# Rework of the layer's pair schedule: where the k chunks are issued, which PSUM bank each product uses, and the order of moves and middle work on ScalarE and VectorE

A Trainium2 kernel in raw Bass, reviewed for correctness before it was run.

## The reference

~~~python
import numpy as np
import jax
import jax.numpy as jnp
def _softmax(x, axis=-1):
    return jax.nn.softmax(x, axis=axis)
def _gelu(x):
    return jax.nn.gelu(x, approximate=True)
def _silu(x):
    return jax.nn.silu(x)
def _sigmoid(x):
    return jax.nn.sigmoid(x)
def _layernorm(x, axis=-1, eps=1e-05):
    m = jnp.mean(x, axis=axis, keepdims=True)
    v = jnp.var(x, axis=axis, keepdims=True)
    return (x - m) / jnp.sqrt(v + eps)
def _scatter_add(tgt, idx, src, axis=0):
    return tgt.at[idx].add(src)
def _segment_sum(src, seg, n):
    return jax.ops.segment_sum(src, seg, n)
kernel_name = 'mk_lm_tower_d1_tok_ids1024_r4_e821d6'
def setup_inputs(seed: int=0):
    np.random.seed(seed)
    _w = jnp.asarray
    def _rec_inputs():
        import jax
        import jax.numpy as jnp
        _rk = jax.random.key(seed)
        x = jax.random.randint(jax.random.fold_in(_rk, 1), (8, 512), 0, 2048, jnp.int32)
        return x
    x = _rec_inputs()
    def _L0_tok_setup():
        import jax, jax.numpy as jnp
        import numpy as np
        CODEBOOK_SIZE = 2048
        CODEBOOK_DIM = 256
        HIDDEN_DIM = 1024
        OUT_DIM = 256
        B, M = (32, 144)
        key = jax.random.key(seed)
        k_idx, k_cb, k_w1, k_w2 = jax.random.split(key, 4)
        index = jax.random.randint(k_idx, (B, M), 0, CODEBOOK_SIZE, dtype=jnp.int32)
        codebook = CODEBOOK_DIM ** 0.5 * jax.random.normal(k_cb, (CODEBOOK_SIZE, CODEBOOK_DIM), dtype=jnp.float32)
        s1 = 1.0 / np.sqrt(CODEBOOK_DIM)
        s2 = 1.0 / np.sqrt(HIDDEN_DIM)
        W1 = s1 * jax.random.normal(k_w1, (CODEBOOK_DIM, HIDDEN_DIM), dtype=jnp.float32)
        b1 = jnp.zeros((HIDDEN_DIM,), dtype=jnp.float32)
        W2 = s2 * jax.random.normal(k_w2, (HIDDEN_DIM, OUT_DIM), dtype=jnp.float32)
        b2 = jnp.zeros((OUT_DIM,), dtype=jnp.float32)
        return {'index': index, 'codebook': codebook, 'W1': W1, 'b1': b1, 'W2': W2, 'b2': b2}
    _L0_tok_all = _L0_tok_setup()
    _L0_tok_in = {k: v for k, v in _L0_tok_all.items() if k in ('codebook', 'W1', 'b1', 'W2', 'b2')}
    del _L0_tok_all
    def _L0_attn_setup():
        import jax, jax.numpy as jnp
        import numpy as np
        B, T = (2, 512)
        TOK, POS = (128, 128)
        H, D, KVH = (16, 64, 4)
        key = jax.random.key(seed)
        ks = jax.random.split(key, 7)
        def w(k, shape, fan_in):
            return jax.random.normal(k, shape, jnp.float32) / np.float32(np.sqrt(fan_in))
        x = jax.random.normal(ks[0], (B, T, TOK + POS), jnp.float32)
        Wq = w(ks[1], (POS, H * D), POS)
        Wk = w(ks[2], (POS, KVH * D), POS)
        Wv = w(ks[3], (TOK, KVH * D), TOK)
        Wo = w(ks[4], (H * D, TOK + POS), H * D)
        q_phase_angle = 0.1 * jax.random.normal(ks[5], (H,), jnp.float32)
        alibi_log_slopes = jnp.full((H,), np.float32(np.log(np.log(10.0))))
        return dict(x=x, Wq=Wq, Wk=Wk, Wv=Wv, Wo=Wo, q_phase_angle=q_phase_angle, alibi_log_slopes=alibi_log_slopes)
    _L0_attn_all = _L0_attn_setup()
    _L0_attn_in = {k: v for k, v in _L0_attn_all.items() if k in ('Wq', 'Wk', 'Wv', 'Wo', 'q_phase_angle', 'alibi_log_slopes')}
    del _L0_attn_all
    def _L0_ffn_setup():
        import jax, jax.numpy as jnp
        import numpy as np
        D_MODEL, D_FF, RANK = (256, 1024, 64)
        B, S = (4, 1024)
        key = jax.random.key(seed)
        ks = jax.random.split(key, 7)
        return {'x': jax.random.normal(ks[0], (B, S, D_MODEL), dtype=jnp.float32), 'U1': jax.random.normal(ks[1], (D_MODEL, RANK), dtype=jnp.float32) * 0.02, 'V1': jax.random.normal(ks[2], (RANK, D_FF), dtype=jnp.float32) * 0.02, 'b1': jnp.zeros((D_FF,), dtype=jnp.float32), 'U2': jax.random.normal(ks[3], (D_FF, RANK), dtype=jnp.float32) * 0.02, 'V2': jax.random.normal(ks[4], (RANK, D_MODEL), dtype=jnp.float32) * 0.02, 'b2': jnp.zeros((D_MODEL,), dtype=jnp.float32)}
    _L0_ffn_all = _L0_ffn_setup()
    _L0_ffn_in = {k: v for k, v in _L0_ffn_all.items() if k in ('U1', 'V1', 'b1', 'U2', 'V2', 'b2')}
    del _L0_ffn_all
    return {'x': x, 'L0_tok_codebook': _L0_tok_in['codebook'], 'L0_tok_W1': _L0_tok_in['W1'], 'L0_tok_b1': _L0_tok_in['b1'], 'L0_tok_W2': _L0_tok_in['W2'], 'L0_tok_b2': _L0_tok_in['b2'], 'L0_attn_Wq': _L0_attn_in['Wq'], 'L0_attn_Wk': _L0_attn_in['Wk'], 'L0_attn_Wv': _L0_attn_in['Wv'], 'L0_attn_Wo': _L0_attn_in['Wo'], 'L0_attn_q_phase_angle': _L0_attn_in['q_phase_angle'], 'L0_attn_alibi_log_slopes': _L0_attn_in['alibi_log_slopes'], 'L0_ffn_U1': _L0_ffn_in['U1'], 'L0_ffn_V1': _L0_ffn_in['V1'], 'L0_ffn_b1': _L0_ffn_in['b1'], 'L0_ffn_U2': _L0_ffn_in['U2'], 'L0_ffn_V2': _L0_ffn_in['V2'], 'L0_ffn_b2': _L0_ffn_in['b2']}
def reference(x, L0_tok_codebook, L0_tok_W1, L0_tok_b1, L0_tok_W2, L0_tok_b2, L0_attn_Wq, L0_attn_Wk, L0_attn_Wv, L0_attn_Wo, L0_attn_q_phase_angle, L0_attn_alibi_log_slopes, L0_ffn_U1, L0_ffn_V1, L0_ffn_b1, L0_ffn_U2, L0_ffn_V2, L0_ffn_b2):
    import jax
    import jax.numpy as jnp
    def _L0_tok_ref(index, codebook, W1, b1, W2, b2):
        import jax, jax.numpy as jnp
        import numpy as np
        CODEBOOK_SIZE = 2048
        CODEBOOK_DIM = 256
        HIDDEN_DIM = 1024
        OUT_DIM = 256
        B, M = (32, 144)
        quantized = jnp.take(codebook, index, axis=0)
        h = jax.nn.gelu(jnp.einsum('bmd,dh->bmh', quantized, W1) + b1)
        rec = jnp.einsum('bmh,ho->bmo', h, W2) + b2
        return rec
    def _L0_attn_ref(x, Wq, Wk, Wv, Wo, q_phase_angle, alibi_log_slopes):
        import jax, jax.numpy as jnp
        import numpy as np
        B, T = (2, 512)
        TOK, POS = (128, 128)
        H, D, KVH = (16, 64, 4)
        b, t, _ = x.shape
        x_tok = x[:, :, :TOK]
        x_pos = x[:, :, TOK:]
        q = (x_pos @ Wq).reshape(b, t, H, D).transpose(0, 2, 1, 3)
        k = (x_pos @ Wk).reshape(b, t, KVH, D).transpose(0, 2, 1, 3)
        v = (x_tok @ Wv).reshape(b, t, KVH, D).transpose(0, 2, 1, 3)
        c = jnp.cos(q_phase_angle)[None, :, None, None]
        s = jnp.sin(q_phase_angle)[None, :, None, None]
        q2 = q.reshape(b, H, t, D // 2, 2)
        q0, q1 = (q2[..., 0], q2[..., 1])
        q = jnp.stack([q0 * c - q1 * s, q0 * s + q1 * c], axis=-1).reshape(b, H, t, D)
        rep = H // KVH
        k = jnp.repeat(k, rep, axis=1)
        v = jnp.repeat(v, rep, axis=1)
        att = jnp.einsum('bhqd,bhkd->bhqk', q, k) / np.float32(np.sqrt(D))
        pos = jnp.arange(t)
        rel = (pos[:, None] - pos[None, :]).astype(jnp.float32)
        att = att + jnp.exp(alibi_log_slopes)[None, :, None, None] * rel[None, None]
        mask = pos[:, None] >= pos[None, :]
        att = jnp.where(mask[None, None], att, -jnp.inf)
        m = jnp.max(att, axis=-1, keepdims=True)
        e = jnp.exp(att - m)
        att = e / (1.0 + jnp.sum(e, axis=-1, keepdims=True))
        out = jnp.einsum('bhqk,bhkd->bhqd', att, v)
        out = out.transpose(0, 2, 1, 3).reshape(b, t, H * D)
        return out @ Wo
    def _L0_ffn_ref(x, U1, V1, b1, U2, V2, b2):
        import jax, jax.numpy as jnp
        import numpy as np
        D_MODEL, D_FF, RANK = (256, 1024, 64)
        B, S = (4, 1024)
        P = jnp.einsum('bsd,dr->bsr', x, U1)
        H = jax.nn.gelu(jnp.einsum('bsr,rf->bsf', P, V1) + b1)
        Q = jnp.einsum('bsf,fr->bsr', H, U2)
        return jnp.einsum('bsr,rd->bsd', Q, V2) + b2
    h = _L0_tok_ref(x, L0_tok_codebook, L0_tok_W1, L0_tok_b1, L0_tok_W2, L0_tok_b2)
    h = h + _L0_attn_ref(_layernorm(h, axis=-1), L0_attn_Wq, L0_attn_Wk, L0_attn_Wv, L0_attn_Wo, L0_attn_q_phase_angle, L0_attn_alibi_log_slopes)
    h = h + _L0_ffn_ref(_layernorm(h, axis=-1), L0_ffn_U1, L0_ffn_V1, L0_ffn_b1, L0_ffn_U2, L0_ffn_V2, L0_ffn_b2)
    return h
_drawn_inputs = setup_inputs
def setup_inputs(seed=0):
    import zlib
    import numpy as np
    out = dict(_drawn_inputs(seed))
    spreads = {'L0_tok_b1': (0.0, 0.8),
     'L0_tok_b2': (0.0, 0.8),
     'L0_attn_alibi_log_slopes': (0.834032416343689, 0.6),
     'L0_ffn_b1': (0.0, 0.8),
     'L0_ffn_b2': (0.0, 0.8)}
    factors = {'L0_attn_Wq': 8.0,
     'L0_attn_Wk': 8.0,
     'L0_attn_q_phase_angle': 8.0,
     'L0_ffn_U1': 8.0,
     'L0_ffn_V1': 8.0,
     'L0_ffn_U2': 8.0,
     'L0_ffn_V2': 8.0}
    for name, (base, spread) in spreads.items():
        noise = np.random.default_rng([zlib.crc32(name.encode()), seed]).standard_normal(out[name].shape)
        drawn = base * np.exp(spread * noise) if base else spread * noise
        out[name] = jnp.asarray(drawn.astype(out[name].dtype))
    for name, factor in factors.items():
        out[name] = (out[name] * factor).astype(out[name].dtype)
    return out
~~~

## The kernel before

This version passed the check below.

Parts that the change does not touch are left out, as marked.

~~~python
import concourse.bass as bass
from concourse import mybir
from contextlib import ExitStack
F32 = mybir.dt.float32
F32R = mybir.dt.float32r
I32 = mybir.dt.int32
U32 = mybir.dt.uint32
ALU = mybir.AluOpType
ACT = mybir.ActivationFunctionType
P = 128
ROWS, DIM, HID = 2048, 256, 1024
B, T = 8, 512
NT = T // P
HEADS, D, KVH = 16, 64, 4
REP = HEADS // KVH
PAIRS = HEADS // 2
RANK, FF = 64, 1024
KD = DIM // P
KH = HID // P
KF = FF // P
EPS = 1e-5
TRI = T * (NT + 1) // 2
ROW = DIM + P + KVH * D
MASKED = 1e30
LEAST_SLOPE = 1e-10
Q_AT = {3: 0, 0: 512, 2: 640, 1: 1024}
P_AT = {3: 0, 0: 513, 2: 642, 1: 1027}
K_AT = {0: 0, 1: 512, 3: 896, 2: 1024}
Q_ORDER = (3, 2, 0, 1)
SUM_AT = {q: n for n, q in enumerate(Q_ORDER)}
UNITS = ((3,), (2, 0), (1,))
UNIT_AT = {3: 0, 2: 0, 0: 384, 1: 0}
UNIT_DONE = (2, 6, 8)
PAIR_ORDER = [(q, e, u) for u in range(len(UNITS)) for e in range(2) for q in UNITS[u]]
PAIR_NO = {(q, e): n for n, (q, e, u) in enumerate(PAIR_ORDER)}
def lm_tower(nc, x, codebook, W1, b1, W2, b2, Wq, Wk, Wv, Wo, angle, log_slope, U1, V1, c1, U2, V2, c2, out):
    table = nc.dram_tensor("token_table", (ROWS, ROW), F32, kind="Internal").ap()
    early_rows = nc.dram_tensor("early_rows", (ROWS, DIM + P), F32, kind="Internal").ap()
    early_values = nc.dram_tensor("early_values", (ROWS, KVH * D), F32, kind="Internal").ap()
    with ExitStack() as ctx:
        def sem(name):
            return ctx.enter_context(nc.semaphore(name))
        def sb(name, shape, dt=F32):
            return ctx.enter_context(nc.sbuf_tensor(name, shape, dt))
# ... lines 45 to 68 left out
        ps = ctx.enter_context(nc.psum_tensor("ps", [P, 8 * 512], F32))
# ... lines 70 to 75 left out
def token_table(nc, part, env):
    g = env
    bank, ident, causal, slope = g["bank"], g["ident"], g["causal"], g["slope"]
    def sem(name):
        return part.enter_context(nc.semaphore(name))
    def sb(name, shape, dt=F32):
        return part.enter_context(nc.sbuf_tensor(name, shape, dt))
    CH = 512
    NC = ROWS // CH
    STEPS = NC * KH
    BEHIND, HID_RING = 2, 4
# ... lines 87 to 140 left out
    TURN_AT, VALUES_AT = 6, 7
    with nc.Block() as block:
# ... lines 143 to 274 left out
        def _(dve):
# ... lines 276 to 285 left out
            def keep_rows(i):
                for n in range(2):
# ... lines 288 to 297 left out
                    dve.tensor_tensor(made[:, 2 * n:2 * n + 2, 0:DIM], both,
                                      b2_row[:, :].unsqueeze(1).broadcast_to([P, 2, DIM]), ALU.add).then_inc(row_kept, 1)
            def norm_front(i):
                dve.wait_ge(row_kept, 2 * i + 2)
# ... lines 302 to 308 left out
                step(ins)
                dve.tensor_scalar(var[:, :], row_mv[:, :, 1], EPS, None, ALU.add).then_inc(var_done, 1)
            def norm_back(i):
                dve.wait_ge(guess_done, i + 1)
# ... lines 313 to 343 left out
            for n in range(STEPS):
# ... lines 345 to 365 left out
                if n in halves:
# ... lines 367 to 369 left out
                    if n == 6:
                        low.then_inc(wv_low, 1)
                if n == 13:
                    dve.wait_ge(trig_out, 3)
# ... lines 374 to 392 left out
                if n == 25:
                    step(dve.tensor_tensor(pairs(rot, 1), pairs(rot, 1), pairs(rot2, 1), ALU.add))
                if n == 30:
                    step(dve.tensor_copy(g["wq_hi"][:, :], rot[:, :]))
# ... lines 397 to 402 left out
        def _(pe):
# ... lines 404 to 413 left out
            def first_product(n):
# ... lines 415 to 420 left out
                for k in range(KD):
                    if n == 0 or n == KH // 2:
                        pe.wait_ge(w1_low, n // (KH // 2) * KD + k + 1)
                    pe.matmul(hid_bank(n), w1_hi[:, k, cols], ct_hi[:, i % 2, k, :], start=k == 0, stop=False)
# ... lines 425 to 465 left out
                if n % KH == 3 and n // KH + 1 < NC:
                    turn_rows(n // KH + 1)
                if n >= BEHIND:
                    second_product(n - BEHIND)
                if KH <= n < STEPS and n % KH == TURN_AT:
                    turn_tokens(n // KH - 1)
                if KH <= n < STEPS and n % KH == VALUES_AT:
                    make_values(n // KH - 1)
            for n in range(30):
                pe.matmul(hid_bank(1), w1_hi[:, 0, 0:P], w1_hi[:, 0, 0:CH], start=True, stop=True)
ALL = B * HEADS
O_RING = 10
FF_RING = 4
ALL_PAIRS = ALL // 2
P_RING = 4
SLOTS = ALL_PAIRS + 2
def early(t):
    i, j = divmod(t, PAIRS)
    out = []
    if t + 1 < ALL_PAIRS:
        out.append(("q", t + 1, 0))
    if 1 <= i < B and j in (2, 3):
        out.append(("w", i - 1, 2 * (j - 2)))
    return out
def middle(t):
    i, j = divmod(t, PAIRS)
    return [({5: "y", 6: "u", 7: "d"}[j], i - 1, 0)] if 1 <= i < B and j in (5, 6, 7) else []
def late(t):
    i, j = divmod(t, PAIRS)
    out = []
    if t % 2 == 0 and t // 2 + 1 < ALL // REP:
        out.append(("k", t // 2 + 1, 0))
    if i + 1 < B and j == 3:
        out.append(("x", i + 1, 0))
    if 1 <= i < B:
        b = i - 1
        if j in (2, 3):
            out.append(("w", b, 2 * (j - 2) + 1))
        if j == 5:
            out.append(("y", b, 1))
        if j == 6:
            out += [("f", b, m) for m in range(4)]
            for m in (4, 6):
                out += [("g", b, m - 4), ("g", b, m - 3), ("f", b, m), ("f", b, m + 1)]
            out += [("g", b, m) for m in range(4, KF)]
        if j == 7:
            out.append(("d", b, 1))
    return out
def burst(t):
    return ("f", t // PAIRS - 1, 0) in late(t)
def layer(nc, part, env):
    g = env
    ident, causal, slope, bank, idx = g["ident"], g["causal"], g["slope"], g["bank"], g["idx"]
    def sem(name):
        return part.enter_context(nc.semaphore(name))
    def sb(name, shape, dt=F32):
        return part.enter_context(nc.sbuf_tensor(name, shape, dt))
# ... lines 523 to 542 left out
    turn_ps = g["ps"][:, 2 * 512:2 * 512 + TRI]
    o_bank, a_bank, c_bank = bank(5), bank(6), bank(7)
    y_bank = (c_bank, a_bank)
    rows_in, stored = sem("rows_in"), sem("stored")
    first_rows_in, first_values_in = sem("first_rows_in"), sem("first_values_in")
# ... lines 548 to 556 left out
                                                 sem("normed"))
    first_normed = sem("first_normed")
    turned, moved, valued = sem("turned"), sem("moved"), sem("valued")
    o_high, o_low = sem("o_high"), sem("o_low")
    w_full, h_added = sem("w_full"), sem("h_added")
    u_full, u_high, u_low = sem("u_full"), sem("u_high"), sem("u_low")
    ff_full, ff_made, ff_used = sem("ff_full"), sem("ff_made"), sem("ff_used")
    z_high, z_low = sem("z_high"), sem("z_low")
    d_full, d_added = sem("d_full"), sem("d_added")
    end_var, end_guess, end_xn = sem("end_var"), sem("end_guess"), sem("end_xn")
    end_y_full, end_y_high, end_y_low = sem("end_y_full"), sem("end_y_high"), sem("end_y_low")
    end_u_full, end_u_high, end_u_low = sem("end_u_full"), sem("end_u_high"), sem("end_u_low")
    end_f_full, end_f_made, end_g_full = sem("end_f_full"), sem("end_f_made"), sem("end_g_full")
    end_z_high, end_z_low, end_d_full, end_d_added = (sem("end_z_high"), sem("end_z_low"), sem("end_d_full"),
                                                      sem("end_d_added"))
    opening = [("x", 0, 0), ("k", 0, 0), ("q", 0, 0)]
    home = {("x", 0, 0): c_bank, ("q", 0, 0): bank(4)}
    every = [("k", 0, 0)] + [use for t in range(SLOTS) for use in early(t) + middle(t) + late(t)]
    def bank_of(kind, n, m):
        if (kind, n, m) in home:
            return home[kind, n, m]
        if kind in "qx" or (kind, m) in (("y", 1), ("f", 2), ("f", 6)) or kind == "k" and n % 2 == 0:
            return a_bank
        return c_bank
    before = {}
    for shared in (a_bank, c_bank):
        uses = [use for use in every if bank_of(*use) is shared and (use[0] not in "fg" or use[0] == "f" and use[2] in (2, 6)
                                                                    or use[0] == "g" and use[2] == 0)]
        before.update(zip(uses[1:], uses))
    emptied = {"q": lambda p, m: (q_low, p + 1), "k": lambda c, m: (k_low, c + 1),
               "x": lambda b, m: (x_low, b + 1),
               "w": lambda b, t: (h_added, NT * b + t + 1),
               "y": lambda b, k: (y_low, KD * b + k + 1), "u": lambda b, m: (u_low, b + 1),
               "f": lambda b, m: (ff_made, KF * b + m + 1),
               "g": lambda b, m: (z_low, b + 1), "d": lambda b, n: (d_added, 2 * b + n + 1)}
    def f_bank(n, m):
        return (bank(0), bank(1), a_bank, o_bank)[m % 4]
    def last_w(m):
        return bank(m)
    HALF = T // 2
    end_y = [g["ps"][:, a * 512:(a + 2) * 512].rearrange("p (k n) -> p k n", k=KD)[:, :, 0:HALF] for a in (6, 2)]
    end_u = [bank(4)[:, 0:HALF], bank(5)[:, 0:HALF]]
    end_d = [bank(2), bank(3)]
    end_z_ps = end_u
    end_f = [last_w(0)[:, 0:HALF], bank(6)[:, 0:HALF], bank(7)[:, 0:HALF], last_w(1)[:, 0:HALF]]
# ... lines 602 to 613 left out
    with nc.Block() as block:
        @block.sync
        def _(sp):
# ... lines 617 to 621 left out
            for b in range(B - 1):
                sp.wait_ge(d_added, 2 * b + 2)
                sp.dma_start(g["out"][b:b + 1, :, :].rearrange("a (t p) n -> p (a t) n", p=P), h[:, b % 3, :, :])\
                    .then_inc(stored, 16)
# ... lines 626 to 631 left out
        def _(pool):
# ... lines 633 to 662 left out
            gather(1)
            for t in range(ALL_PAIRS):
                i, j = divmod(t, PAIRS)
                normalize(t, 0)
                normalize(t, 1)
# ... lines 668 to 672 left out
                if i >= 1 and j == 6:
                    b = i - 1
                    pool.wait_ge(xn_done, norm_no["y", b])
                    pool.tensor_tensor(h[:, b % 3, :, :], h[:, b % 3, :, :],
                                       g["c2_row"][:, :].unsqueeze(1).broadcast_to([P, NT, DIM]), ALU.add)\
                        .then_inc(c2_added, 1)
            for half in range(2):
# ... lines 680 to 683 left out
        def _(act):
            def exps(t, u, heads=(0, 1)):
                for q, e, of in PAIR_ORDER:
                    if of == u and e in heads:
# ... lines 688 to 690 left out
                        act.activation(at, at, ACT.Exp, bias=least, scale=-1.0,
                                       accum_out=sums[:, t % 2, e, SUM_AT[q]:SUM_AT[q] + 1]).then_inc(exped, 1)
            def move(s):
                act.wait_ge(turned, s + 1)
                if s >= 2:
                    act.wait_ge(valued, s - 1)
                act.activation(turned_sb[:, s % 2, :], turn_ps, ACT.Copy).then_inc(moved, 1)
            def high(kind, n, m):
                if kind == "q":
                    act.wait_ge(q_full, n + 1)
                    if n >= 2:
                        act.wait_ge(scored, len(UNITS) * (n - 1))
                    act.activation(q_hi[:, n % 2, :], bank_of("q", n, 0), ACT.Copy).then_inc(q_high, 1)
                if kind == "k":
                    act.wait_ge(k_full, n + 1)
                    if n >= 2:
                        act.wait_ge(scored, len(UNITS) * REP // 2 * (n - 1))
                    act.activation(k_hi[:, n % 2, :], bank_of("k", n, 0), ACT.Copy).then_inc(k_high, 1)
                if kind == "x":
                    act.wait_ge(x_full, n + 1)
                    act.activation(pos_hi[:, n % 2, :], bank_of("x", n, m), ACT.Copy).then_inc(x_high, 1)
                if kind == "y":
                    act.wait_ge(y_full, KD * n + m + 1)
# ... lines 714 to 716 left out
                if kind == "u":
                    act.wait_ge(u_full, n + 1)
                    act.activation(rank_both[:, :], c_bank, ACT.Copy).then_inc(u_high, 1)
                if kind == "f":
                    e = KF * n + m
# ... lines 722 to 726 left out
                if kind == "g" and m == KF - 1:
                    act.wait_ge(ff_used, KF * (n + 1))
                    act.activation(z_hi, c_bank, ACT.Copy).then_inc(z_high, 1)
            def o_part(p):
                act.wait_ge(valued, 2 * p + 2)
                if p >= O_RING:
                    act.wait_ge(w_full, NT * ((p - O_RING) // PAIRS + 1))
                act.activation(o_hi[:, p % O_RING, :], o_bank, ACT.Copy).then_inc(o_high, 1)
            act.activation(spare[:, :], ident[:, 0:1], ACT.Exp)
            act.wait_ge(tok_full, 1)
            act.activation(tok_hi, bank(2), ACT.Copy).then_inc(tok_high, 1)
            for n in range(2):
                act.wait_ge(last_full, n + 1)
                act.activation(vals[:, 2 * n:2 * n + 2, :], value_bank(n).rearrange("p (t c) -> p t c", t=2), ACT.Copy)\
                    .then_inc(last_kept, 1)
            for use in opening:
                high(*use)
            for t in range(SLOTS):
                if t < ALL_PAIRS:
                    exps(t, 0, (0,))
                if t >= 2:
                    move(2 * (t - 2) + 1)
                if t < ALL_PAIRS:
                    exps(t, 0, (1,))
                if t == ALL_PAIRS:
                    act.activation(spare[:, :], ident[:, 0:1], ACT.Gelu_apprx_tanh)
                for use in early(t):
                    high(*use)
                if t < ALL_PAIRS:
                    exps(t, 1)
                for use in middle(t):
                    high(*use)
                if t >= 2:
                    o_part(t - 2)
                if 1 <= t <= ALL_PAIRS:
                    move(2 * (t - 1))
                if t < ALL_PAIRS:
                    exps(t, 2)
                for use in late(t):
                    high(*use)
                    if use[0] == "f" and use[2] == KF - 1:
                        act.activation(spare[:, :], ident[:, 0:1], ACT.Exp)
            def y_part(half):
                act.wait_ge(end_y_full, half + 1)
                act.activation(y_hi[:, :, cols(half)], end_y[half], ACT.Copy).then_inc(end_y_high, 1)
            def u_part(half):
                act.wait_ge(end_u_full, half + 1)
                act.activation(rank_both[:, cols(half)], end_u[half], ACT.Copy).then_inc(end_u_high, 1)
            def gelus(half, first_m, end_m):
                for m in range(first_m, end_m):
                    n = KF * half + m
                    act.wait_ge(end_f_full, n + 1)
                    if n >= 2 * FF_RING:
                        act.wait_ge(end_g_full, (n - 2 * FF_RING) // 2 + 1)
                    act.activation(end_ff(n), end_f[n % 4], ACT.Gelu_apprx_tanh, bias=g["c1_col"][:, m:m + 1])\
                        .then_inc(end_f_made, 1)
            def z_part(half):
                act.wait_ge(end_g_full, KF // 2 * (half + 1))
                act.activation(z_hi[:, cols(half)], end_z_ps[half], ACT.Copy).then_inc(end_z_high, 1)
# ... lines 786 to 796 left out
        def _(dve):
# ... lines 798 to 803 left out
            def norm_front(name):
# ... lines 805 to 808 left out
                stepped()
                dve.tensor_scalar(var[:, :], mv[:, :, 1], EPS, None, ALU.add).then_inc(var_done, 1)
            def norm_root(name):
                dve.wait_ge(guess_done, norm_no[name])
# ... lines 813 to 815 left out
                stepped()
                step(dve.tensor_scalar(tmp[:, :], tmp[:, :], -0.5, 1.5, ALU.mult, ALU.add))
                stepped()
                step(dve.tensor_tensor(guess[:, :], guess[:, :], tmp[:, :], ALU.mult))
# ... lines 820 to 828 left out
            def minima(t, u):
                dve.wait_ge(scored, len(UNITS) * t + u + 1)
                for q, e, of in PAIR_ORDER:
                    if of == u:
# ... lines 833 to 837 left out
                        dve.tensor_tensor_reduce(out=probs[:, s % P_RING, start:end],
                                                 in0=bank(e)[:, UNIT_AT[q]:UNIT_AT[q] + P * (q + 1)],
                                                 in1=causal[:, at], scale=slope[:, s % HEADS:s % HEADS + 1], scalar=3e38,
                                                 op0=ALU.add, op1=ALU.min,
                                                 accum_out=probs[:, s % P_RING, end:end + 1]).then_inc(biased, 1)
            def invert(t, u):
# ... lines 844 to 846 left out
            def after_minima(kind, n, m):
                return kind in "gyd" or kind == "k" and bank_of("k", n, m) is c_bank
            def normalize_first(t):
                dve.wait_ge(recip_done, len(UNITS) * t + 2)
# ... lines 851 to 854 left out
            def low(kind, n, m):
                if kind == "q":
                    dve.wait_ge(q_high, n + 1)
                    dve.tensor_tensor(q_lo[:, n % 2, :], bank_of("q", n, 0), q_hi[:, n % 2, :].bitcast(F32), ALU.subtract)\
                        .then_inc(q_low, 1)
                if kind == "k":
                    dve.wait_ge(k_high, n + 1)
                    dve.tensor_tensor(k_lo[:, n % 2, :], bank_of("k", n, 0), k_hi[:, n % 2, :].bitcast(F32), ALU.subtract)\
                        .then_inc(k_low, 1)
                if kind == "x":
                    dve.wait_ge(x_high, n + 1)
                    dve.tensor_tensor(pos_lo[:, n % 2, :], bank_of("x", n, m), pos_hi[:, n % 2, :].bitcast(F32), ALU.subtract)\
                        .then_inc(x_low, 1)
                if kind == "w":
                    dve.wait_ge(w_full, NT * n + m + 1)
                    dve.tensor_tensor(h[:, n % 3, m, :], c_bank[:, 0:DIM], h[:, n % 3, m, :], ALU.add).then_inc(h_added, 1)
                    dve.wait_ge(h_added, NT * n + m + 1)
                    step(dve.bn_stats(stats[:, m, :], h[:, n % 3, m, :]))
                if kind == "y":
                    dve.wait_ge(y_high, KD * n + m + 1)
                    dve.tensor_tensor(y_lo[:, m, :], y_bank[m], y_hi[:, m, :].bitcast(F32), ALU.subtract).then_inc(y_low, 1)
                if kind == "u":
                    dve.wait_ge(u_high, n + 1)
                    dve.tensor_tensor(rank_both[D:P, :], c_bank[D:P, :], rank_both[D:P, :].bitcast(F32), ALU.subtract)\
                        .then_inc(u_low, 1)
                if kind == "g" and m == KF - 1:
                    dve.wait_ge(z_high, n + 1)
                    dve.tensor_tensor(z_lo, c_bank, z_hi.bitcast(F32), ALU.subtract).then_inc(z_low, 1)
                if kind == "d":
                    dve.wait_ge(c2_added, n + 1)
                    dve.wait_ge(d_full, 2 * n + m + 1)
                    two = h[:, n % 3, 2 * m:2 * m + 2, :]
                    dve.tensor_tensor(two, c_bank.rearrange("p (t n) -> p t n", t=2), two, ALU.add).then_inc(d_added, 1)
            def o_rest(p):
                dve.wait_ge(o_high, p + 1)
                dve.tensor_tensor(o_lo[:, p % O_RING, :], o_bank, o_hi[:, p % O_RING, :].bitcast(F32), ALU.subtract)\
                    .then_inc(o_low, 1)
            dve.wait_ge(tok_high, 1)
            dve.tensor_tensor(tok_lo, bank(2), tok_hi.bitcast(F32), ALU.subtract).then_inc(tok_low, 1)
            for use in opening:
                low(*use)
            for t in range(SLOTS):
                i, j = divmod(t, PAIRS)
                if t < ALL_PAIRS:
                    minima(t, 0)
                if 1 <= t <= ALL_PAIRS:
                    invert(t - 1, 2)
                for use in late(t - 1) if t >= 1 else []:
                    if after_minima(*use):
                        low(*use)
                if 1 <= i < B and j == 4:
                    norm_front(("y", i - 1))
                if 1 <= i < B and j == 5:
                    norm_back(("y", i - 1))
                for use in early(t):
                    if use[0] == "w":
                        low(*use)
                if t < ALL_PAIRS:
                    minima(t, 1)
                    invert(t, 0)
                for use in early(t):
                    if use[0] != "w":
                        low(*use)
                if t < ALL_PAIRS:
                    minima(t, 2)
                    invert(t, 1)
                    normalize_first(t)
                for use in middle(t):
                    low(*use)
                if t >= 2:
                    o_rest(t - 2)
                for use in late(t):
                    if not after_minima(*use):
                        low(*use)
                if 1 <= i < B and j == 4:
                    norm_root(("y", i - 1))
            def add_part(half):
                dve.wait_ge(w_full, NT * (B - 1) + 2 * half + 2)
                two = last_h[:, tiles(half), :]
                dve.tensor_tensor(two, last_w(half).rearrange("p (t n) -> p t n", t=2), two, ALU.add).then_inc(h_added, 2)
            def end_stats(half):
                dve.wait_ge(h_added, NT * (B - 1) + 2 * half + 2)
                for t in (2 * half, 2 * half + 1):
                    ins = dve.bn_stats(stats[:, t, :], last_h[:, t, :])
                step(ins)
            def end_variance(half):
                stepped()
                for t in (2 * half, 2 * half + 1):
                    ins = dve.bn_aggr(mv[:, t, :], stats[:, t, :])
                step(ins)
                stepped()
                dve.tensor_scalar(var[:, tiles(half)], mv[:, tiles(half), 1], EPS, None, ALU.add).then_inc(end_var, 1)
            def end_root(half):
                of = lambda t: t[:, tiles(half)]
# ... lines 949 to 952 left out
                stepped()
                step(dve.tensor_scalar(of(tmp), of(tmp), -0.5, 1.5, ALU.mult, ALU.add))
                stepped()
                step(dve.tensor_tensor(of(guess), of(guess), of(tmp), ALU.mult))
# ... lines 957 to 970 left out
            def add_c2(half):
                dve.wait_ge(end_xn, half + 1)
                step(dve.tensor_tensor(last_h[:, tiles(half), :], last_h[:, tiles(half), :],
                                       g["c2_row"][:, :].unsqueeze(1).broadcast_to([P, 2, DIM]), ALU.add))
            def z_rest(half):
                dve.wait_ge(end_z_high, half + 1)
                dve.tensor_tensor(z_lo[:, cols(half)], end_z_ps[half], z_hi[:, cols(half)].bitcast(F32), ALU.subtract)\
                    .then_inc(end_z_low, 1)
            def add_d(half):
                stepped()
                dve.wait_ge(end_d_full, half + 1)
                two = last_h[:, tiles(half), :]
                dve.tensor_tensor(two, end_d[half].rearrange("p (t n) -> p t n", t=2), two, ALU.add)\
                    .then_inc(end_d_added, 1)
            add_part(0)
# ... lines 986 to 1006 left out
        def _(pe):
            def opened(use):
                if use in before:
                    kind, n, m = before[use]
                    over, count = emptied[kind](n, m)
                    pe.wait_ge(over, count)
            def three(dst, pairs, low_of_x=None):
                parts = [x for (wh, wl), (xh, xl) in pairs for x in ((wh, xh), (wl, xh), (wh, xl))]
                for n, (w, x) in enumerate(parts):
# ... lines 1016 to 1025 left out
            def last_products(t, pairs):
# ... lines 1027 to 1035 left out
                return mm
            def last_ahead(t, pairs=range(PAIRS - 2)):
                if t % 2 == 0 and pairs[0] == 0:
                    pe.wait_ge(biased, 2 * NT * ALL_PAIRS)
                pe.wait_ge(o_low, PAIRS * B - 2)
                last_products(t, pairs)
            def last_two(half):
                pe.wait_ge(o_low, PAIRS * B)
                last_products(2 * half, range(PAIRS - 2, PAIRS))
                last_products(2 * half + 1, range(PAIRS - 2, PAIRS)).then_inc(w_full, 2)
            def y_turned(half):
                pe.wait_ge(end_xn, half + 1)
                if half == 0:
                    pe.wait_ge(d_added, 2 * (B - 1))
                else:
                    pe.wait_ge(moved, ALL)
                for k in range(KD):
                    for t in range(2):
# ... lines 1054 to 1056 left out
            def u_made(half):
                pe.wait_ge(end_y_low, half + 1)
                if half == 0:
                    pe.wait_ge(moved, ALL)
                else:
                    pe.wait_ge(o_low, PAIRS * B)
                at = cols(half)
                three(end_u[half], [((both(g["u1_hi"], k), both(g["u1_lo"], k)), (y_hi[:, k, at], y_lo[:, k, at]))
                                    for k in range(KD)]).then_inc(end_u_full, 1)
            def f_made(half, first_m, end_m):
                pe.wait_ge(end_u_low, half + 1)
                for m in range(first_m, end_m):
                    n = KF * half + m
                    if n == 0 or n == 3:
                        pe.wait_ge(h_added, NT * (B - 1) + (2 if n == 0 else 4))
                    if n >= 4:
                        pe.wait_ge(end_f_made, n - 3)
# ... lines 1074 to 1087 left out
            def d_made(half):
                pe.wait_ge(end_z_low, half + 1)
                for t in range(2):
                    at = slice((2 * half + t) * P, (2 * half + t + 1) * P)
                    mm = three(end_d[half][:, t * DIM:(t + 1) * DIM],
                               [((z_hi[:, at], z_lo[:, at]), (g["v2_hi"][:, :], g["v2_lo"][:, :]))])
                mm.then_inc(end_d_full, 1)
# ... lines 1095 to 1097 left out
            def product(kind, n, m):
                if kind == "f" and m < 2:
                    pe.wait_ge(biased, 2 * NT * (PAIRS * (n + 1) + 7))
                elif kind == "f" and m == 3:
                    pe.wait_ge(o_low, PAIRS * (n + 1) + 5)
                elif kind == "f" and m in (4, 5, 7):
                    pe.wait_ge(ff_made, KF * n + m - 3)
                elif kind != "g" or m == 0:
                    opened((kind, n, m))
                if kind == "q":
                    cols = slice(2 * n % HEADS * D, (2 * n % HEADS + 2) * D)
                    b = n // PAIRS
                    pe.wait_ge(x_high, b + 1)
                    three(bank_of("q", n, 0), [((g["wq_hi"][:, cols], g["wq_lo"][:, cols]), (pos_hi[:, b % 2, :], pos_lo[:, b % 2, :]))],
                          (x_low, b + 1))\
                        .then_inc(q_full, 1)
                if kind == "k":
                    b, c = divmod(n, KVH)
                    pe.wait_ge(x_high, b + 1)
                    three(bank_of("k", n, 0), [((both(g["wk_hi"], c), both(g["wk_lo"], c)), (pos_hi[:, b % 2, :], pos_lo[:, b % 2, :]))],
                          (x_low, b + 1))\
                        .then_inc(k_full, 1)
                if kind == "x":
                    if n == 0:
                        pe.wait_ge(first_rows_in, 16 * NT)
                    else:
                        pe.wait_ge(rows_in, 16 * NT * n)
                    turn_rows(bank_of("x", n, m), pos[:, n % 3, :, :]).then_inc(x_full, 1)
                if kind == "w":
                    pe.wait_ge(o_low, PAIRS * (n + 1))
                    tok = slice(m * P, (m + 1) * P)
                    three(c_bank[:, 0:DIM],
                          [((o_hi[:, (PAIRS * n + e) % O_RING, tok], o_lo[:, (PAIRS * n + e) % O_RING, tok]),
                            (g["wo_hi"][:, e, :], g["wo_lo"][:, e, :])) for e in range(PAIRS)]).then_inc(w_full, 1)
                if kind == "y":
                    pe.wait_ge(xn_done, norm_no["y", n])
                    turn_rows(y_bank[m], xn[:, :, m * P:(m + 1) * P]).then_inc(y_full, 1)
                if kind == "u":
                    pe.wait_ge(y_low, KD * (n + 1))
                    three(c_bank, [((both(g["u1_hi"], k), both(g["u1_lo"], k)), (y_hi[:, k, :], y_lo[:, k, :]))
                                   for k in range(KD)]).then_inc(u_full, 1)
                if kind == "f":
                    pe.wait_ge(u_low, n + 1)
                    cols = slice(m * P, (m + 1) * P)
                    dst = f_bank(n, m)
                    pe.matmul(dst, g["v1_hi"][:, cols], rank_both[:, :], start=True, stop=False)
                    pe.matmul(dst, g["v1_lo"][:, cols], rank_both[:, :], start=False, stop=True).then_inc(ff_full, 1)
                if kind == "g":
                    e = KF * n + m
                    pe.wait_ge(ff_made, e + 1)
                    half = slice(m % 2 * D, (m % 2 + 1) * D)
                    pe.matmul(c_bank[half, :], g["u2"][:, m, :], ff[:, e % FF_RING, :], start=m < 2, stop=m >= KF - 2,
                              skip_group_check=True, tile_position=(0, m % 2 * D)).then_inc(ff_used, 1)
                if kind == "d":
                    pe.wait_ge(z_low, n + 1)
                    for t in (2 * m, 2 * m + 1):
                        tok = slice(t * P, (t + 1) * P)
                        mm = three(c_bank[:, (t % 2) * DIM:(t % 2 + 1) * DIM],
                                   [((z_hi[:, tok], z_lo[:, tok]), (g["v2_hi"][:, :], g["v2_lo"][:, :]))])
                    mm.then_inc(d_full, 1)
            def scores(t, u):
                if u == 0:
                    pe.wait_ge(q_low, t + 1)
                    pe.wait_ge(k_low, t // 2 + 1)
                    if t >= 1:
                        pe.wait_ge(biased, 2 * NT * t)
                    if t >= 1 and burst(t - 1):
                        pe.wait_ge(ff_made, KF * (t // PAIRS - 1) + 6)
                else:
                    pe.wait_ge(biased, 2 * NT * t + UNIT_DONE[u - 1])
                slot = t // 2 % 2
                for q in UNITS[u]:
                    for n, (w, x) in enumerate(((q_hi, k_hi), (q_lo, k_hi), (q_hi, k_lo))):
                        for e in range(2):
                            rows = slice(e * D, (e + 1) * D)
                            mm = pe.matmul(bank(e)[:, UNIT_AT[q]:UNIT_AT[q] + P * (q + 1)], w[rows, t % 2, q * P:(q + 1) * P],
                                           x[rows, slot, 0:P * (q + 1)], start=n == 0, stop=n == 2, tile_position=(e * D, 0))
                mm.then_inc(scored, 1)
            def turn(s):
                pe.wait_ge(normed, s + 1)
                pe.wait_ge(first_normed, s // 2 + 1)
                if s >= 1:
                    pe.wait_ge(moved, s)
                else:
                    pe.wait_ge(last_kept, 2)
                for k in range(NT):
# ... lines 1184 to 1187 left out
            def values(s, tiles):
# ... lines 1189 to 1198 left out
                for k in tiles:
                    for e in range(2):
                        rows = slice(e * D, (e + 1) * D)
                        mm = pe.matmul(o_bank[rows, P * k:T], v_rows[:, b % 3, k, n // REP * D:(n // REP + 1) * D],
                                       turned_sb[:, (s + e) % 2, K_AT[k]:K_AT[k] + T - P * k],
                                       start=k == 0, stop=k == NT - 1, skip_group_check=True, tile_position=(0, e * D))
# ... lines 1205 to 1223 left out
            for t in range(SLOTS):
                if t < ALL_PAIRS:
                    scores(t, 0)
                if t >= 2:
                    turn(2 * (t - 2) + 1)
                for use in early(t):
                    product(*use)
                if t < ALL_PAIRS:
                    scores(t, 1)
                if t == ALL_PAIRS:
                    last_ahead(0)
                if t == ALL_PAIRS + 1:
                    last_ahead(2, range(PAIRS // 2 - 1))
                if t >= 2:
                    values(2 * (t - 2), (0, 1))
                if 1 <= t <= ALL_PAIRS:
                    turn(2 * (t - 1))
                for use in middle(t):
                    product(*use)
                if t < ALL_PAIRS:
                    scores(t, 2)
                if t >= 2:
# ... lines 1246 to 1253 left out
            last_two(1)
            pe.wait_ge(moved, ALL)
            filler(bank(4), 4)
            y_turned(0)
# ... lines 1258 to 1276 left out
_INS = ["x", "L0_tok_codebook", "L0_tok_W1", "L0_tok_b1", "L0_tok_W2", "L0_tok_b2", "L0_attn_Wq", "L0_attn_Wk",
        "L0_attn_Wv", "L0_attn_Wo", "L0_attn_q_phase_angle", "L0_attn_alibi_log_slopes", "L0_ffn_U1", "L0_ffn_V1",
        "L0_ffn_b1", "L0_ffn_U2", "L0_ffn_V2", "L0_ffn_b2"]
_OUT = ((B, T, DIM), "float32")
def kernel(**inputs):
# ... lines 1282 to 1287 left out
    for name in _INS:
        a = _np.ascontiguousarray(inputs[name])
        arrays[f"in_{name}_dram"] = a
        args.append(nc.dram_tensor(f"in_{name}_dram", a.shape, _mybir.dt.from_np(a.dtype), kind="ExternalInput").ap())
    shape, dtype = _OUT
    args.append(nc.dram_tensor("out_dram", shape, _mybir.dt.from_np(_np.dtype(dtype)), kind="ExternalOutput").ap())
# ... lines 1294 to 1297 left out
~~~

## The change

The change aims to shorten the steady pair loop by spreading the small products better over the two shared PSUM banks. The first k chunk of each next batch moves from the end of pair 6, where the feed-forward burst sits, to the early part of pair 7. The q, k and d products get a new bank map, so that the second d half no longer queues behind the first. ScalarE moves the turned probabilities before its middle work, and VectorE finishes the u and d products before inverting the second unit's sums.

~~~diff
--- before.py
+++ after.py
@@ -483,8 +483,10 @@
     i, j = divmod(t, PAIRS)
     out = []
     if t + 1 < ALL_PAIRS:
         out.append(("q", t + 1, 0))
+        if j == PAIRS - 1:
+            out.append(("k", (t + 1) // 2, 0))
     if 1 <= i < B and j in (2, 3):
         out.append(("w", i - 1, 2 * (j - 2)))
     return out
 def middle(t):
@@ -492,9 +494,9 @@
     return [({5: "y", 6: "u", 7: "d"}[j], i - 1, 0)] if 1 <= i < B and j in (5, 6, 7) else []
 def late(t):
     i, j = divmod(t, PAIRS)
     out = []
-    if t % 2 == 0 and t // 2 + 1 < ALL // REP:
+    if t % 2 == 0 and j != PAIRS - 2:
         out.append(("k", t // 2 + 1, 0))
     if i + 1 < B and j == 3:
         out.append(("x", i + 1, 0))
     if 1 <= i < B:
@@ -574,11 +576,13 @@
     every = [("k", 0, 0)] + [use for t in range(SLOTS) for use in early(t) + middle(t) + late(t)]
     def bank_of(kind, n, m):
         if (kind, n, m) in home:
             return home[kind, n, m]
-        if kind in "qx" or (kind, m) in (("y", 1), ("f", 2), ("f", 6)) or kind == "k" and n % 2 == 0:
-            return a_bank
-        return c_bank
+        if kind == "q":
+            return c_bank if n % PAIRS in (1, 7) else a_bank
+        if kind == "k":
+            return a_bank if n % KVH == 2 else c_bank
+        return a_bank if kind == "x" or (kind, m) in (("y", 1), ("f", 2), ("f", 6), ("d", 1)) else c_bank
     before = {}
     for shared in (a_bank, c_bank):
         uses = [use for use in every if bank_of(*use) is shared and (use[0] not in "fg" or use[0] == "f" and use[2] in (2, 6)
                                                                     or use[0] == "g" and use[2] == 0)]
@@ -753,16 +757,16 @@
                 for use in early(t):
                     high(*use)
                 if t < ALL_PAIRS:
                     exps(t, 1)
+                if 1 <= t <= ALL_PAIRS:
+                    move(2 * (t - 1))
                 for use in middle(t):
                     high(*use)
+                if t < ALL_PAIRS:
+                    exps(t, 2)
                 if t >= 2:
                     o_part(t - 2)
-                if 1 <= t <= ALL_PAIRS:
-                    move(2 * (t - 1))
-                if t < ALL_PAIRS:
-                    exps(t, 2)
                 for use in late(t):
                     high(*use)
                     if use[0] == "f" and use[2] == KF - 1:
                         act.activation(spare[:, :], ident[:, 0:1], ACT.Exp)
@@ -883,9 +887,10 @@
                 if kind == "d":
                     dve.wait_ge(c2_added, n + 1)
                     dve.wait_ge(d_full, 2 * n + m + 1)
                     two = h[:, n % 3, 2 * m:2 * m + 2, :]
-                    dve.tensor_tensor(two, c_bank.rearrange("p (t n) -> p t n", t=2), two, ALU.add).then_inc(d_added, 1)
+                    dve.tensor_tensor(two, bank_of(kind, n, m).rearrange("p (t n) -> p t n", t=2), two, ALU.add)\
+                        .then_inc(d_added, 1)
             def o_rest(p):
                 dve.wait_ge(o_high, p + 1)
                 dve.tensor_tensor(o_lo[:, p % O_RING, :], o_bank, o_hi[:, p % O_RING, :].bitcast(F32), ALU.subtract)\
                     .then_inc(o_low, 1)
@@ -916,12 +921,17 @@
                     if use[0] != "w":
                         low(*use)
                 if t < ALL_PAIRS:
                     minima(t, 2)
+                for use in middle(t):
+                    if use[0] != "y":
+                        low(*use)
+                if t < ALL_PAIRS:
                     invert(t, 1)
                     normalize_first(t)
                 for use in middle(t):
-                    low(*use)
+                    if use[0] == "y":
+                        low(*use)
                 if t >= 2:
                     o_rest(t - 2)
                 for use in late(t):
                     if not after_minima(*use):
@@ -1151,9 +1161,9 @@
                 if kind == "d":
                     pe.wait_ge(z_low, n + 1)
                     for t in (2 * m, 2 * m + 1):
                         tok = slice(t * P, (t + 1) * P)
-                        mm = three(c_bank[:, (t % 2) * DIM:(t % 2 + 1) * DIM],
+                        mm = three(bank_of(kind, n, m)[:, (t % 2) * DIM:(t % 2 + 1) * DIM],
                                    [((z_hi[:, tok], z_lo[:, tok]), (g["v2_hi"][:, :], g["v2_lo"][:, :]))])
                     mm.then_inc(d_full, 1)
             def scores(t, u):
                 if u == 0:
~~~

## The check

The check is the build for the chip, then a run in the instruction-level simulator with its race detector on. The run must end, and the outputs must be finite and agree with the reference within bounds. The ways it can end:

A. it passes
B. a data race: two accesses to the same memory (SBUF, PSUM or DRAM) that nothing orders, a PSUM bank conflict among them
C. a semaphore race: a wait that different increments can meet, or an increment or clear that is not ordered with a wait and can change what the wait sees
D. deadlock or hang: instructions wait on each other for ever, whether the build finds the cycle, the simulator stops, or the run times out
E. NaN or inf turns up in an output or on the way
F. wrong values: finite, but they differ from the reference by more than the check allows
G. a read of memory that was never written or still holds another tile's data, or an access out of bounds
H. the build refuses the kernel: no space, an operand or instruction that the hardware rules do not allow, or a check of the builder such as low-precision accumulation
I. the chip stops the program with an error

## The review, before the run

**Bank map in the opening (least trusted place).** `opening` is x0, k0, q0, and `home` pins x0 to `c_bank` and q0 to `bank(4)`. The old rule put k0 in `a_bank` (`n % 2 == 0`), so the three products had three banks. The new rule is `return a_bank if n % KVH == 2 else c_bank`, and 0 % 4 is 0, so k0 now lands in `c_bank` on top of x0.

x0 has two readers. ScalarE copies `c_bank` to `pos_hi` and raises `x_high`. VectorE then waits for `x_high` and subtracts from `c_bank` into `pos_lo`, raising `x_low`.

`opened(("k",0,0))` adds no wait. `every` starts with k0 and does not contain x0, so k0 is the first `c_bank` use and has no entry in `before`. What remains is `pe.wait_ge(x_high, b + 1)`, with `(x_low, b + 1)` handed to `three` as `low_of_x`. The body of `three` is partly hidden. Its parts run (wh,xh), (wl,xh), (wh,xl), and the separate `x_high` wait makes sense only if `x_low` is awaited before the third part.

So k0's first matmul, with start set, writes `c_bank` once `x_high` is 1. At that moment VectorE's 512-column read of `c_bank` is released by the same count, and nothing orders the two. The Trainium skill's PSUM page calls a TensorE write against a VectorE access of one bank and quadrant a collision. Here the bytes are the same too, so `pos_lo` could also be computed from k0's partial product.

**k list at the tail.** The old guard `t // 2 + 1 < ALL // REP` is gone. `SLOTS` is 66, so `late(64)` is evaluated with j = 0, and `t % 2 == 0 and j != PAIRS - 2` is true. It yields `("k", 33, 0)`.
- ScalarE would wait for `k_full` 34, while k0 to k31 give 32 and one extra product gives at most 33.
- If TensorE's hidden late loop issues that product, it waits for `x_high` 9, and only eight x products exist.

This is a certain hang, but at slot 64, long after the opening.

**k chunks inside the loop.** k4, k8 up to k28 come from `early(7)`, `early(15)` and so on, and none is lost or repeated. `k_hi` reuse for n = 4 waits for `scored` 18, which covers pairs 0 to 5, the last readers of k2. `scores(8,0)` waits for `k_low` 5, met by slot 7's early low. Safe.

**Shared banks in steady state.**
- q1 in `c_bank` waits for k0's `k_low` 1, and k1 waits for `q_low` 2.
- In a burst slot q(8b+7) waits for y0, u waits for that q, and g0 waits for u. f2 in `a_bank` waits for y1.
- In slot 7, q waits for f6 through `ff_made` and k waits for g through `z_low`. d0 waits for that `k_low`, and d1 in `a_bank` waits for q.
- The next q(8b+9) waits for d0, and q(8b+10) waits for d1 through `d_added`. Safe.

**d in two banks.** Writer and reader both use `bank_of(kind, n, m)`, and the `d_added` counts stay in the order m = 0, 1. `y_turned(0)` still waits for 14 before it writes banks 6 and 7.

**Moves on ScalarE.** `move(2t-2)` keeps its waits on `turned` and `valued`, so `turned_sb` reuse is guarded as before. TensorE reaches the rest of `values` after `scores(t,2)`, which needs only `minima(t,1)`. No cycle appears.

**VectorE split.** u and d lows now come after `minima(t,2)` and before `invert(t,1)`. The high of u on ScalarE needs nothing that VectorE issues later.

**Shapes, numerics, build.** All slices stay in range, for k33 too (slot 1, column group 1). Arithmetic is unchanged and no new operand form appears.

Two faults stand. The opening collision is met first; the hang would end the run later, or would be the result if `three` awaited `x_low` before its first part.

Chances: A 1%, B 72%, C 1%, D 23%, E 0%, F 2%, G 1%, H 0%, I 0%.

Forecast: B

## The result

The version failed with a data race.

~~~text
PsumBankConflict: PSUM bank conflict (core 0): PE WRITE(ps) and the earlier DVE READ(ps) both use PSUM bank 7, partitions 0-31, and nothing orders them: the earlier instruction is DVE instruction #173 and engine PE is only synchronized with DVE instructions through #172. Two engines may not access one 2048-byte PSUM bank within the same 32-partition quadrant at the same time, reads included and whether or not their bytes overlap (here partitions 0-127 on DVE and 0-127 on PE): the bank is one single-ported RAM per partition and the hardware does not arbitrate. On trn2 the NEFF runs to completion and NRT reports TRAINIUM_NC_ERROR_TYPE_PSUM_COLLISION (NRT_EXEC_COMPLETED_WITH_ERR, code 1004), a colliding read can return corrupted data and a colliding Activation or DVE write is mostly dropped; measured for every pairing of a PE write, an Activation read or write and a DVE read or write in one block, clean across quadrants and across banks. Order the two with a semaphore wait, or put them on different banks. (neuron-cc's scheduler fences such pairs, in a pass concourse does not run; Tile serializes the accesses to each PSUM bank.)
Prior Instruction I-4524 : DVE TensorTensor wait:S[x_high]>=1 out=[dt.float32r@pos_lo_set:[[1024, 128], [1, 512]]] in=[dt.float32@ps_set+3584:[[4096, 128], [1, 512]], dt.float32@pos_hi_set:[[1024, 128], [1, 512]]] op=AluOpType.subtract  update:S[x_low]++1
Current Instruction I-6733 :  PE Matmult wait:S[x_high]>=1 out=[dt.float32@ps_set+3584:[[4096, 128], [1, 512]]] in=[dt.float32r@pos_hi_set:[[1024, 128], [1, 512]], dt.float32r@wk_hi_set:[[512, 128], [1, 128]]] start_tensor_calc=True stop_tensor_calc=False tile_size=(128, 128) tile_position=(0, 0) 
~~~

## The repair

A later version passed the same check. Against the failing version:

~~~diff
--- before.py
+++ after.py
@@ -489,19 +489,19 @@
     if 1 <= i < B and j in (2, 3):
         out.append(("w", i - 1, 2 * (j - 2)))
     return out
 def middle(t):
     i, j = divmod(t, PAIRS)
     return [({5: "y", 6: "u", 7: "d"}[j], i - 1, 0)] if 1 <= i < B and j in (5, 6, 7) else []
 def late(t):
     i, j = divmod(t, PAIRS)
     out = []
-    if t % 2 == 0 and j != PAIRS - 2:
+    if t % 2 == 0 and j != PAIRS - 2 and t // 2 + 1 < ALL // REP:
         out.append(("k", t // 2 + 1, 0))
     if i + 1 < B and j == 3:
         out.append(("x", i + 1, 0))
     if 1 <= i < B:
         b = i - 1
         if j in (2, 3):
             out.append(("w", b, 2 * (j - 2) + 1))
         if j == 5:
             out.append(("y", b, 1))
@@ -574,19 +574,19 @@
     opening = [("x", 0, 0), ("k", 0, 0), ("q", 0, 0)]
     home = {("x", 0, 0): c_bank, ("q", 0, 0): bank(4)}
     every = [("k", 0, 0)] + [use for t in range(SLOTS) for use in early(t) + middle(t) + late(t)]
     def bank_of(kind, n, m):
         if (kind, n, m) in home:
             return home[kind, n, m]
         if kind == "q":
             return c_bank if n % PAIRS in (1, 7) else a_bank
         if kind == "k":
-            return a_bank if n % KVH == 2 else c_bank
+            return a_bank if n == 0 or n % KVH == 2 else c_bank
         return a_bank if kind == "x" or (kind, m) in (("y", 1), ("f", 2), ("f", 6), ("d", 1)) else c_bank
     before = {}
     for shared in (a_bank, c_bank):
         uses = [use for use in every if bank_of(*use) is shared and (use[0] not in "fg" or use[0] == "f" and use[2] in (2, 6)
                                                                     or use[0] == "g" and use[2] == 0)]
         before.update(zip(uses[1:], uses))
     emptied = {"q": lambda p, m: (q_low, p + 1), "k": lambda c, m: (k_low, c + 1),
                "x": lambda b, m: (x_low, b + 1),
                "w": lambda b, t: (h_added, NT * b + t + 1),
~~~

## Which parts matter

Each of these was run through the same check:

- only the part of the repair at lines 498 to 498 (from `if t % 2 == 0 and j != PAIRS - 2:`) of the failing version: failed with a data race, as before
- only the part of the repair at lines 583 to 583 (from `return a_bank if n % KVH == 2 else c_bank`) of the failing version: deadlocked ("DeadlockException: Deadlock detected! / simulate(): machine quiescent with 44 timeline(s) still parked — deadlock: /   core 0 I-12993: parked on DeviceAcquire { device: Engine { engine: PE, component: WAIT_STAGE }, role: OTHER, parts: DeviceParts { mask: 65535, mode: 0 } }")

## Why

**The fault.** The new rule `return a_bank if n % KVH == 2 else c_bank` moves the first k chunk. For n = 0, 0 % 4 is 0, so k0 goes to `c_bank`. The replaced rule (`kind == "k" and n % 2 == 0`) sent it to `a_bank`. The line `home = {("x", 0, 0): c_bank, ("q", 0, 0): bank(4)}` already puts x0 in `c_bank`, and `c_bank` is `bank(7)`. That is offset 7 × 512 = 3584, the `ps_set+3584` in both printed instructions.

The order of events in the opening is as follows.

1. TensorE makes x0 in `c_bank`. ScalarE copies it to `pos_hi` and raises `x_high` to 1.
2. VectorE waits for `x_high` 1 and subtracts, reading `c_bank` and writing `pos_lo`. It raises `x_low` only when done. This is the DVE read in the message.
3. TensorE's k0 also waits for `x_high` 1, and its first matmul then writes `c_bank`. This is the Matmult with `start_tensor_calc=True`, `wk_hi_set` and `pos_hi_set`.

One count releases both the reader and the overwriter. The bank bookkeeping adds nothing. `every` starts with k0 and does not contain x0, so k0 is the first `c_bank` use. `zip(uses[1:], uses)` gives the first use no predecessor, and `opened` issues no wait. The message says the same from the other side: TensorE is synchronized only through #172, and the read is #173. It also shows that `x_low` is not awaited before the first matmul of `three`.

**A second, independent fault.** The line `if t % 2 == 0 and j != PAIRS - 2:` dropped the upper bound. `SLOTS` is 66, so slot 64 (j = 0) yields k33, although the chunks end at k31 (`ALL // REP` is 32).

In code order, TensorE's product for k33 waits for `x_high` 9 before it can raise `k_full`. The x products are n = 0 to 7, all issued before slot 64, so `x_high` stops at 8. ScalarE's `high("k", 33, 0)` waits for `k_full` 34. k0 to k31 give 32 and k33 could add one, so 34 is out of reach even if TensorE ran that product. ScalarE therefore waits on TensorE, and TensorE, if its partly hidden late loop issues k33, waits on an x product that no line issues.

**The repair.** `n == 0 or n % KVH == 2` puts k0 back in `a_bank`, so x0, k0 and q0 have three banks again. This cures the race, because TensorE no longer writes bank 7 while x0 is being read. The later first `c_bank` use, q1, follows k0 and q0 on TensorE, and their products take `(x_low, b + 1)`.

The guard `t // 2 + 1 < ALL // REP` removes k33 and has nothing to do with the race. The runs of parts agree: with only the guard the race stayed, and with only the bank line the version deadlocked. Both lines are needed to pass.

The rest of the change (the d banks, the ScalarE move order, the VectorE split, the k chunks in `early`) stands untouched in the passing version.

**Not settled.** The body of `three` and TensorE's late loop are partly left out. The deadlock report shows one of 44 parked timelines and names no semaphore, so k33 as its cause rests on the counts and on the guard being the only remaining difference. Awaiting `x_low` before k0's first matmul should also order the pair (not run).

## On a chip

Yes, when the two overlap in time, though no run on a chip is shown. The Trainium skill's PSUM page, and the tool message with it, say that a TensorE write meeting a VectorE read in one bank and quadrant raises a collision error (status 1004) and that the read can return wrong data. By the code the bytes are also the same, so even without an exact overlap in time `pos_lo` could be computed from k0's partial product instead of x0.

## The review in hindsight

The review was right, in both cause and letter. The deciding step was to evaluate the new bank rule at n = 0 and set it against `home`: "so k0 now lands in `c_bank` on top of x0". It then asked what orders the two. It found that k0 "is the first `c_bank` use and has no entry in `before`", and that the same `x_high` count releases VectorE's read and TensorE's write. The two instructions in the tool message are the ones it named.

It also found k33 at slot 64 and put that hang after the race. The run with only the bank line repaired deadlocked, which fits. Its remaining doubt, whether `three` waits for `x_low` before its first part, concerned a partly hidden body. It handled this by reasoning from the separate `x_high` wait, and the printed Matmult confirms it.

## What to carry to other kernels

When a bank map is rewritten, evaluate it at the first items and compare them with any hand-placed exceptions. A predecessor table built by pairing consecutive uses gives its first entry no wait, and it knows nothing of a tenant left out of the list. When a high and a low read of one bank follow each other on two engines, the next writer must be ordered after the later reader, for example by a wait for its semaphore; a wait for the one that releases it is not enough. When a loop's guard is reshaped, evaluate it in the drain slots past the last real item too, where one extra use can leave waits that no increment meets.
